# A change to a kernel

A Trainium2 kernel in raw Bass. Each change is traced through the code before it is run; then its result is given, and at the end why.

## The inputs

From the reference program:

~~~python
kernel_name = 'mk_conv_attn_hybrid_d4_conv_nchw128_r4_69c72a'
~~~

The reference program's inputs, by name, type and shape:

~~~text
x: float32 [4, 32, 16, 16]
L0_conv_wq: float32 [4, 32]
L0_conv_bq: float32 [4]
L0_conv_wk: float32 [4, 32]
L0_conv_bk: float32 [4]
L0_conv_wv: float32 [32, 32]
L0_conv_bv: float32 [32]
L0_conv_gamma: float32 [1]
L1_conv_gn_weight: float32 [32]
L1_conv_gn_bias: float32 [32]
L1_conv_w1: float32 [64, 32]
L1_conv_b1: float32 [64]
L1_conv_w2: float32 [32, 64]
L1_conv_b2: float32 [32]
L2_attn_Wq: float32 [32, 32]
L2_attn_Wk: float32 [32, 32]
L2_attn_Wv: float32 [32, 32]
L2_ffn_sigma: float32 [16]
L2_ffn_phi: float32 [1024, 16]
L2_ffn_M_u: float32 [4, 3, 32, 32]
L2_ffn_M_phi_plus: float32 [4, 16, 32, 32]
L2_ffn_M_phi_minus: float32 [4, 16, 32, 32]
L2_ffn_log_weights: float32 [4]
L2_ffn_gumbel: float32 [4]
L3_attn_mask: bool [4, 1024]
L3_attn_wq_w: float32 [512, 32]
L3_attn_wq_b: float32 [512]
L3_attn_wk_w: float32 [512, 32]
L3_attn_wk_b: float32 [512]
L3_attn_wv_w: float32 [512, 32]
L3_attn_wv_b: float32 [512]
L3_attn_dense_w: float32 [32, 512]
L3_attn_dense_b: float32 [32]
L3_ffn_router_w: float32 [32, 8]
L3_ffn_router_b: float32 [8]
L3_ffn_expert_w: float32 [8, 32, 32]
L3_ffn_expert_b: float32 [8, 32]
~~~

## The kernel

This version passes the check below. Parts that the changes do not touch are left out, as marked.

~~~python
from contextlib import ExitStack
import numpy as np
import concourse.bass as bass
from concourse import mybir
B, C, HW = 4, 32, 16
N = HW * HW
P = 128
NH = N // P
PAD = HW + 2
KN = 9
HEADS = 16
HG = HEADS // 4
KF = 16
NRES = 4
NE = 8
NE_SUM = 5
XA = 2 * (C + 1)
TAPS = 3
PH = 4
NA = N // PH
# ... lines 21 to 26 left out
AX = mybir.AxisListType.X
MAGIC = 12582912.0
# ... lines 29 to 31 left out
(COL_BQ, COL_BK, COL_GAMMA, COL_BV, COL_GNW, COL_GNB, COL_B1, COL_B2, COL_SIGMA,
 COL_COS, COL_SIN, COL_LOGW, COL_GUMBEL, COL_RES, COL_MCOS, COL_MSIN, COL_KVM, COL_QS, COL_QL, COL_KS, COL_KL,
 COL_WS, COL_WL, COL_ONE, COL_SGN, COL_FIRST, NCOL) = (
# ... lines 35 to 42 stand in the diff
    at, out = 0, {}
    for name, width in parts.items():
        out[name] = (at, at + width)
        at += width
    return out, at
P1, W1 = places(C1)
P2, W2 = places(C2)
P3, W3 = places(C3)
P4, W4 = places(C4)
WQ, WK, WE, WR, W3S = 0, 512, 1024, 1024 + NE * C, 1024 + NE * C + NE
def build(nc, x, w0, cols, c1, c2, c3, wqkv2, wmlp1, wmlp2, mstu, phi, mu,
          wva, dwbd, kone, denseb, w3, c4, out):
    with ExitStack() as ctx:
        def sb(name, shape, dt=F32):
            return ctx.enter_context(nc.sbuf_tensor(name, shape, dt))
        sems = {}
        def s(name):
            if name not in sems:
                sems[name] = ctx.enter_context(nc.semaphore(name))
            return sems[name]
        x_cl = sb("x_cl", [P, N])
        w0_sb = sb("w0_sb", [P, 3, P])
        col = sb("col", [P, NCOL])
        c1_sb = sb("c1_sb", [P, W1])
        c2_sb = sb("c2_sb", [P, W2])
        c3_sb = sb("c3_sb", [P, W3])
        c4_sb = sb("c4_sb", [P, W4])
        wqkv2_sb = sb("wqkv2_sb", [P, 3, P])
# ... lines 71 to 79 left out
        w3_sb = sb("w3_sb", [P, W3S])
        def part(tile, table, name):
            return tile[:, table[name][0]:table[name][1]]
# ... lines 83 to 91 stand in the diff
        csd = part(c4_sb, P4, "csd")
        csy = part(c4_sb, P4, "csy")
        seld = part(c4_sb, P4, "seld")
        sely = part(c4_sb, P4, "sely")
        ident_bf = sb("ident_bf", [P, P], BF16)
        ident_hf = sb("ident_hf", [P, P], F16)
# ... lines 98 to 103 stand in the diff
        vtok = sb("vtok", [P, NH, B, C])
        nmax = sb("nmax", [P, NH, B])
        psum = sb("psum", [P, NH, B])
        rgt = sb("rgt", [P, N])
        pr = sb("pr", [P, B, NH * N])
        pT = sb("pT", [P, B, NH, N])
        x0 = sb("x0", [P, N])
# ... lines 111 to 140 stand in the diff
        xe = sb("xe", [P, N])
        x1 = sb("x1", [P, N])
        sq = sb("sq", [P, N])
        rstd = sb("rstd", [P, N])
        xln = sb("xln", [P, N])
        w2_sb = sb("w2_sb", [P, P])
        g2 = sb("g2", [P, N])
        t2 = sb("t2", [P, N])
        wl = sb("wl", [P, 40])
# ... lines 150 to 152 left out
        gtap = sb("gtap", [P, 2, TROWS, 2, N], F16)
        big = sb("big", [P, PH * TBLK])
        ftap = big[:, :].bitcast(F16).rearrange("p (k c t) -> p k c t", k=2, c=PH)
        ftap_j = ftap[:, :, :, :].rearrange("p k c (m j) -> p k j (c m)", j=NA)
        ident_neg = sb("ident_neg", [P, P], F16)
# ... lines 158 to 164 left out
        xa = sb("xa", [P, NH, B, XA])
# ... lines 166 to 171 left out
        ksb = sb("ksb", [P, B * HG, 32])
# ... lines 173 to 175 left out
        r3 = sb("r3", [P, NH, B, 64], BF16)
# ... lines 177 to 183 left out
        xst = sb("xst", [P, NH * B, 4, C], F16)
        xs = sb("xs", [P, NH, B, P], F16)
        whi = sb("whi", [P, W3S], F16)
        wst = sb("wst", [P, W3S], F16)
        lg = sb("lg", [P, NH * B, NE])
# ... lines 189 to 196 stand in the diff
        x_out = sb("x_out", [P, N])
        ps = ctx.enter_context(nc.psum_tensor("ps", [P, 8, 512], F32))
# ... lines 199 to 212 stand in the diff
            ("in_phi", [(phi_sb, phi)]),
            ("in_mstu", [(mstu_sb, mstu), (mu_sb, mu)]),
            ("in_c", [(c2_sb, c2), (c3_sb, c3)]),
            ("in_d", [(wqkv2_sb, wqkv2)]),
# ... lines 217 to 220 left out
        first_loads = [
            ("in_cols", [(col, cols)]),
# ... lines 223 to 230 stand in the diff
        block = ctx.enter_context(nc.Block())
        @block.sync
        def _(sp):
            for name, group in loads:
# ... lines 235 to 249 stand in the diff
        @block.gpsimd
        def _(pool):
            g = nc.gpsimd
            g.memset(ones_bf[:, :], 1.0).then_inc(s("filled"), 1)
            pool_count = [0]
            def step(ins):
                pool_count[0] += 1
                ins.then_inc(s("pool_step"), 1)
                pool.wait_ge(s("pool_step"), pool_count[0])
            pool.wait_ge(s("in_cols"), landed["in_cols"])
            pool.wait_ge(s("in_phi"), landed["in_phi"])
            phases = phi_sb[:, :].rearrange("p (q s j) -> p q s j", q=2, s=2)
            step(g.tensor_tensor(phases, phases, col[:, None, COL_SGN:COL_SGN + 2, None].broadcast_to([P, 2, 2, NA]), ALU.mult))
            soft, hard, mix = wl[:, 4:8], wl[:, 0:4], wl[:, 20:24]
            pool.wait_ge(s("tap_weight"), 1)
            g.tensor_scalar(phim[:, :], phi_sb[:, :], wl[:, 14:15], None, ALU.mult).then_inc(s("phim"), 1)
            g.memset(gtap[:, :, :, 0, 0::NA], 0.0).then_inc(s("filled"), 1)
            pool.wait_ge(s("in_b"), landed["in_b"])
            g.tensor_scalar(ident_neg[:, :], ident, -1.0, None, ALU.mult).then_inc(s("filled"), 1)
            pool.wait_ge(s("in_mstu"), landed["in_mstu"])
            step(g.tensor_scalar(wl[:, 24:28], mix, TAP_SCALE, None, ALU.mult))
            step(g.tensor_tensor(muw[:, :, :], mu_sb[:, :, :], wl[:, 24:28, None].broadcast_to([P, NRES, 8 * TAPS]),
# ... lines 272 to 278 stand in the diff
            g.memset(xst[:, :, 3, 0:2], 1.0).then_inc(s("filled"), 1)
            g.memset(r3[:, :, :, :], 0.0).then_inc(s("filled"), 1)
            g.tensor_copy(ident_bf[:, :], ident).then_inc(s("filled"), 1)
            g.tensor_copy(ident_hf[:, :], ident).then_inc(s("filled"), 1)
            for h in range(NH):
# ... lines 284 to 290 stand in the diff
            step(g.tensor_tensor(segw[:, :, :], seg, hard[:, :, None].broadcast_to([P, NRES, NA]), ALU.mult))
            step(g.tensor_tensor(segw[:, 0:2, :], segw[:, 0:2, :], segw[:, 2:4, :], ALU.add))
            g.tensor_tensor(segm[:, :], segw[:, 0, :], segw[:, 1, :], ALU.add).then_inc(s("segm"), 1)
            pool.wait_ge(s("dstat"), 1)
            g.tensor_scalar(cnt[:, :], absd[:, :], dstat[:, 1:2], dstat[:, 4:5], ALU.subtract, ALU.mult
# ... lines 296 to 301 stand in the diff
                            ).then_inc(s("w3"), 1)
            for h in range(NH):
                pool.wait_ge(s("xlt"), h + 1)
                src = xlt[:, B * h:B * h + B, :]
                g.tensor_scalar(xa[:, h, :, 0:C], src, col[:, COL_COS + h:COL_COS + h + 1], None, ALU.mult)
                g.tensor_scalar(xa[:, h, :, C + 1:2 * C + 1], src, col[:, COL_SIN + h:COL_SIN + h + 1], None, ALU.mult
                                ).then_inc(s("xa"), 1)
        @block.scalar
        def _(act):
            a = nc.scalar
            step_count = [0]
            def step(ins):
                step_count[0] += 1
                ins.then_inc(s("act_step"), 1)
                act.wait_ge(s("act_step"), step_count[0])
            def ln_tail(nth, center_ps, var_ps):
                act.wait_ge(s("ln_center"), 2 * nth - 1)
                a.activation(sq[:, :], center_ps, ACT.Square).then_inc(s("ln_sq"), 1)
# ... lines 320 to 342 left out
            def taps_low(n):
# ... lines 344 to 346 left out
            def taps_late(k):
                rows = gtap[:, k, :, :, :].rearrange("p g w (r j) -> p g w r j", r=PH)
                act.wait_ge(s("taps_high" if k == 0 else "taps_low"), 4)
                a.activation(rows[:, :, 0, :, 1:NA], rows[:, :, 1, :, 0:NA - 1], ACT.Copy).then_inc(s("taps_late"), 1)
# ... lines 351 to 361 left out
            a.activation(k0[:, :], bank(7, 0, N), ACT.Identity, bias=col[:, COL_BK:COL_BK + 1]).then_inc(s("k0"), 1)
            act.wait_ge(s("v0_ps"), 1)
            a.activation(vtok[:, :, :, :].rearrange("p h b c -> p (h b c)"), bank(5, 0, N), ACT.Copy).then_inc(s("v0"), 1)
            act.wait_ge(s("gbv"), 1)
            a.activation(xg[:, :], x_cl[:, :], ACT.Identity, bias=wl[:, 30:31]).then_inc(s("xg"), 1)
            for b in range(B):
                act.wait_ge(s("nmax0"), b + 1)
                for h in range(NH):
                    ins = a.activation(pr[:, b, N * h:N * h + N], sc_bank[:, b, h, :], ACT.Exp,
                                       bias=nmax[:, h, b:b + 1], accum_out=psum[:, h, b:b + 1])
                ins.then_inc(s("p0"), 1)
            act.wait_ge(s("pT0_ps"), 4)
            a.activation(pT[:, 3, 1, :], bank(2, 0, N), ACT.Copy).then_inc(s("pT0_b"), 1)
            act.wait_ge(s("rex_ps"), 1)
            a.activation(rgt[:, :], bank(4, 0, N), ACT.Copy, scale=col[:, COL_GAMMA:COL_GAMMA + 1]).then_inc(s("rgt"), 1)
            taps_high(0)
            taps_high(1)
            act.wait_ge(s("gn_stat"), 1)
            act.wait_ge(s("eps_ready"), 1)
# ... lines 381 to 412 stand in the diff
            ln_tail(1, bank(6, 0, N), bank(6, 256, 512))
            act.wait_ge(s("v2_ps"), 1)
            a.activation(vtok[:, :, :, :].rearrange("p h b c -> p (h b c)"), bank(7, 0, N), ACT.Copy).then_inc(s("v2"), 1)
            for b in range(B):
                act.wait_ge(s("nmax2"), b + 1)
                for h in range(NH):
                    ins = a.activation(pr[:, b, 128 * h:128 + 256 * h], bank(b, 128 * h, 128 + 256 * h), ACT.Exp,
                                       bias=nmax[:, h, b:b + 1], accum_out=psum[:, h, b:b + 1])
                ins.then_inc(s("p2"), 1)
            act.wait_ge(s("pT2_ps"), 4)
            a.activation(pT[:, 3, 1, 0:128], bank(2, 0, 128), ACT.Copy).then_inc(s("pT2_b"), 1)
            act.wait_ge(s("rex_ps"), 2)
            a.activation(rgt[:, :], bank(5, 0, N), ACT.Copy).then_inc(s("rgt"), 1)
            ln_tail(2, bank(6, 0, N), bank(6, 256, 512))
            act.wait_ge(s("u4_ps"), 2)
            a.activation(u4[:, 0, :, :].rearrange("p b (h a) -> p h b a", h=2),
                         bank(7, 0, 256).rearrange("p (h b a) -> p h b a", h=2, b=B), ACT.Copy).then_inc(s("u4"), 1)
            act.wait_ge(s("w3"), 1)
            a.activation(whi[:, :], w3_sb[:, :], ACT.Copy, scale=col[:, COL_WS:COL_WS + 1]).then_inc(s("whi"), 1)
# ... lines 432 to 460 left out
        def _(dve):
            v = nc.vector
            chain_count = [0]
            def small(ins):
                chain_count[0] += 1
                ins.then_inc(s("small"), 1)
                dve.wait_ge(s("small"), chain_count[0])
# ... lines 468 to 516 left out
            for b in range(B):
                dve.wait_ge(s("s0"), b + 1)
                v.tensor_reduce(nmax[:, :, b], sc_bank[:, b, :, :], AX, ALU.max, negate=True).then_inc(s("nmax0"), 1)
            for b in range(B):
                if b == 3:
                    dve.wait_ge(s("p0"), B)
                    v.reciprocal(psum[:, :, :], psum[:, :, :]).then_inc(s("prob0"), 1)
# ... lines 524 to 529 left out
            v.tensor_tensor(gy[:, :], bank(6, 0, N), rgt[:, :], ALU.mult).then_inc(s("x0a"), 1)
            dve.wait_ge(s("x0a"), 1)
            dve.wait_ge(s("xg"), 1)
            small(v.tensor_tensor(x0[:, :], gy[:, :], xg[:, :], ALU.add))
            small(v.bn_stats(st6[:, :], x0[:, :]))
# ... lines 535 to 622 stand in the diff
            dve.wait_ge(s("enh"), 1)
            small(v.tensor_tensor(xe[:, :], enh[:, :], x0[:, :], ALU.add))
            dve.wait_ge(s("hid_ps"), 2)
            v.tensor_scalar(hid[:, 1, :], bank(0, 0, N), col[:, COL_B1:COL_B1 + 1], 0.0, ALU.add, ALU.max
                            ).then_inc(s("hid_b"), 1)
            dve.wait_ge(s("mlp_ps"), 1)
            v.scalar_tensor_tensor(out=x1[:, :], in0=bank(5, 0, N), scalar=col[:, COL_B2:COL_B2 + 1], in1=xe[:, :],
                                   op0=ALU.add, op1=ALU.add).then_inc(s("x1"), 1)
# ... lines 631 to 633 left out
            for b in range(B):
                dve.wait_ge(s("s2"), b + 1)
                v.tensor_reduce(nmax[:, 0, b:b + 1], bank(b, 0, 128), AX, ALU.max, negate=True)
                v.tensor_reduce(nmax[:, 1, b:b + 1], bank(b, 128, 384), AX, ALU.max, negate=True).then_inc(s("nmax2"), 1)
            for b in range(B):
                if b == 3:
                    dve.wait_ge(s("p2"), B)
                    v.reciprocal(psum[:, :, :], psum[:, :, :]).then_inc(s("prob2"), 1)
# ... lines 642 to 716 left out
                v.tensor_copy(parts[2], dv).then_inc(s("r3"), 1)
# ... lines 718 to 766 left out
        def _(pe):
            t = nc.tensor
            def keep_clock(n, free):
                for _ in range(n):
                    t.matmul(bank(free), ones_bf[:, 0:P], ones_bf[:, :], start=True, stop=True)
# ... lines 772 to 823 left out
            def tap_recent(n):
                t.matmul(bank(tap_banks[n]).rearrange("p (g r j) -> p g r j", g=2, r=PH)[:, :, 0:TAPS, 0], ident,
                         mumix[:, 6 * n:6 * n + 6].rearrange("p (g l) -> p g l", g=2), start=False, stop=False,
                         skip_group_check=True).then_inc(s("tap_ps"), 1)
            def tap_rest(n):
                pe.wait_ge(s("taps_high"), n + 1)
                t.matmul(bank(tap_banks[n]).rearrange("p (g t) -> p g t", g=2), ident_neg[:, :], gtap[:, 0, 2 * n:2 * n + 2, 1, :],
                         start=False, stop=True, skip_group_check=True).then_inc(s("tap_rest"), 1)
# ... lines 832 to 836 left out
            def turn0(b):
                pe.wait_ge(s("p0"), b + 1)
                for m in range(NH):
                    for h in range(NH):
                        k, lo = (2, 128 * h) if b == 3 and m == 1 else (turned[b], 256 * m + 128 * h)
# ... lines 842 to 867 left out
            pe.wait_ge(s("filled"), filled["ident_neg"])
            tap_rest(0)
# ... lines 870 to 921 stand in the diff
            for j in range(2):
                t.matmul(bank(4 - 4 * j, 0, N), wmlp1_sb[:, j, :], enh[:, :], start=True, stop=True
# ... lines 924 to 930 left out
            pe.wait_ge(s("filled"), filled["causal_bf"])
            pe.wait_ge(s("filled"), filled["ident_bf"])
            for b in range(B):
                for k in range(2):
                    t.matmul(bank(b, 256 * k, 256 * k + 128), ident_bf[:, :], causal_bf[:, :], start=(k == 0), stop=False,
                             skip_group_check=True)
            keep_clock(8, 7)
            pe.wait_ge(s("w2"), 1)
# ... lines 939 to 945 left out
            for b in range(B):
                t.matmul(bank(b, 0, 128), strip(g2, b, 0, 128), strip(xln, b, 0, 128), start=False, stop=False,
                         skip_group_check=True)
            for b in range(B):
                t.matmul(bank(b, 128, 384), strip(g2, b, 128, 256), strip(xln, b), start=False, stop=True,
                         skip_group_check=True).then_inc(s("s2"), 1)
# ... lines 952 to 1111 left out
            for bp in range(2):
                pe.wait_ge(s("ycs"), bp + 1)
                for h in range(NH):
                    c0 = 128 * h + 64 * bp
                    mm = t.matmul(bank(4, c0, c0 + 64), ycs[:, bp, 128 * h:128 * h + 128], sely, start=False, stop=True,
                                  skip_group_check=True)
# ... lines 1118 to 1134 left out
            for h in range(NH):
# ... lines 1136 to 1139 left out
                if h == 1:
                    pe.wait_ge(s("esum"), 1)
                    mm = t.matmul(bank(6, 0, 128), esum[:, :], ident, start=False, stop=True)
                mm.then_inc(s("fin_ps"), 1)
def blocks(m):
    m = np.asarray(m)
    r, c = m.shape
    o = np.zeros((4 * r, 4 * c), m.dtype)
    for b in range(4):
        o[b * r:(b + 1) * r, b * c:(b + 1) * c] = m
    return o
def constants():
# ... lines 1152 to 1172 stand in the diff
    selr = np.zeros((2, 64, HG, 4, 32), f)
    for k in range(3):
        for hd in range(HEADS):
            selr[:, 16 * k + hd, hd // 4, hd % 4, :] = 1
    c3 = np.concatenate([np.broadcast_to(seg.reshape(1, -1), (P, NRES * NA)), selr.reshape(P, -1)], 1)
    pos = f(1.57) * np.arange(N, dtype=f) / f(N)
    rows = np.arange(P)
    trig = np.stack([np.cos(pos), np.sin(pos)]).astype(f)
    strip = rows % 32
# ... lines 1182 to 1188 left out
    return dict(
        c1=c1, c2=c2, c3=c3, c4=c4,
        kone=kone,
        cols=dict(cos=np.cos(pos).reshape(NH, P).T, sin=np.sin(pos).reshape(NH, P).T,
# ... lines 1193 to 1220 left out
    cols = _np.concatenate([
        strips(qpad(a["L0_conv_bq"])), strips(qpad(a["L0_conv_bk"])), row(a["L0_conv_gamma"]),
        strips(a["L0_conv_bv"]), strips(a["L1_conv_gn_weight"]), strips(a["L1_conv_gn_bias"]),
        _np.tile(a["L1_conv_b1"], 2)[:, None], strips(a["L1_conv_b2"]),
        _np.tile(a["L2_ffn_sigma"], 8)[:, None], kc["cos"], kc["sin"],
        row(a["L2_ffn_log_weights"]), row(a["L2_ffn_gumbel"]), kc["res"], kc["mcos"], kc["msin"], kc["kvm"], kc["split"],
# ... lines 1227 to 1260 left out
~~~

## The check

Each version is built for the chip and then run in the instruction-level simulator with its race detector on. The run must end, and the outputs must be finite and agree with the reference within bounds. A version can fail by a data race, a semaphore race, a deadlock, NaN or inf, wrong values, a read of memory that it has not written, or a refusal by the build. The simulator fills memory that was never written with NaN and refuses most reads of bytes that still belong to an earlier tile.

## Change 1, to the kernel above

~~~diff
--- before.py
+++ after.py
@@ -35,8 +35,9 @@
     0, 1, 2, 3, 4, 5, 6, 7, 8, 9, 11, 13, 17, 21, 25, 26, 27, 31, 32, 33, 34, 35, 36, 37, 38, 40, 44)
 TROWS = C // PH
 TBLK = TROWS * N
-C1 = dict(ident=128, center=128, mean=128, bo=4)
-C2 = dict(lap=NH * N, lower=KN * KN, rankoff=NE + 2, pair=128, causal=128)
+C1 = dict(ident=128, center=128, mean=128)
+C2 = dict(lapc=C, lapn=C, slide=2 * C - B, rank9=NH * KN * B, counts=NH * NH * KN * B, rankoff=NE + 2, pair=128,
+          causal=128)
 C4 = dict(csd=N, csy=N, seld=HEADS, sely=2 * C)
 C3 = dict(seg=NRES * NA, selr=HG * 128)
 def places(parts):
@@ -83,9 +84,9 @@
         ident = part(c1_sb, P1, "ident")
         center = part(c1_sb, P1, "center")
         meanw = part(c1_sb, P1, "mean")
-        bo = part(c1_sb, P1, "bo")
-        lap = part(c2_sb, P2, "lap").rearrange("p (h n) -> p h n", h=NH)
-        lower = part(c2_sb, P2, "lower").rearrange("p (j k) -> p j k", j=KN)
+        lapc = part(c2_sb, P2, "lapc")
+        lapn = part(c2_sb, P2, "lapn")
+        slide = part(c2_sb, P2, "slide")
         rankoff = part(c2_sb, P2, "rankoff")
         pairw = part(c2_sb, P2, "pair")
         seg = part(c3_sb, P3, "seg").rearrange("p (i a) -> p i a", i=NRES)
@@ -98,6 +99,10 @@
         causal_bf = sb("causal_bf", [P, P], BF16)
         selr_bf = sb("selr_bf", [P, HG, P], BF16)
         ones_bf = sb("ones_bf", [P, 512], BF16)
+        ident_bn = sb("ident_bn", [P, P], BF16)
+        rank9_bf = sb("rank9_bf", [P, NH * KN * B], BF16)
+        counts_bf = sb("counts_bf", [B, NH, NH * KN * B], BF16)
+        cnt_bf = sb("cnt_bf", [B, N], BF16)
         q0 = sb("q0", [P, N])
         k0 = sb("k0", [P, N])
         xg = sb("xg", [P, N])
@@ -111,30 +116,26 @@
         st6 = sb("st6", [P, 6])
         st2 = sb("st2", [P, 2])
         rs = sb("rs", [P, 2])
+        yp = sb("yp", [P, PAD, PAD])
+        sqp = sb("sqp", [P, PAD, PAD])
         y3 = sb("y3", [P, 3, PAD, HW])
-        sq3 = sb("sq3", [P, 3, PAD, HW])
-        ptc = sb("ptc", [P, NH, P])
-        prod = sb("prod", [P, 8, NH, P])
-        gst6 = sb("gst6", [P, 6])
-        gmv = sb("gmv", [P, 2])
-        gme = sb("gme", [P, 2])
+        pd = sb("pd", [P, 4, PAD, PAD])
+        sums = sb("sums", [P, N])
+        prod = sb("prod", [P, 6, NH, P])
+        gme = sb("gme", [P, 1])
         gmu = sb("gmu", [P, 8])
         gy = sb("gy", [P, N])
-        av = sb("av", [P, NH, B])
         absd = sb("absd", [B, N])
         dstat = sb("dstat", [B, 8])
         cnt = sb("cnt", [B, N])
-        rk = sb("rk", [P, KN, NH * B])
-        n2 = sb("n2", [P, KN, NH * B])
-        rn = sb("rn", [P, KN, NH * B])
-        nt = sb("nt", [P, KN, NH * B])
-        sim = sb("sim", [P, KN, NH * B])
-        dot = sb("dot", [P, KN, NH * B])
-        ge = sb("ge", [P, KN, KN, NH * B])
-        gd = sb("gd", [P, KN, KN, NH * B])
-        rank = sb("rank", [P, KN, NH * B])
-        wts = sb("wts", [P, KN, NH * B])
-        wsum = sb("wsum", [P, NH * B])
+        n2 = sb("n2", [P, NH, KN * B])
+        rn = sb("rn", [P, NH, KN * B])
+        nt = sb("nt", [P, NH, KN * B])
+        near = sb("near", [P, NH, KN * B])
+        sim = sb("sim", [P, NH, KN * B])
+        ge = sb("ge", [P, KN - 1, NH, (KN - 1) * B], BF16)
+        wts = sb("wts", [P, NH, KN * B])
+        wsum = sb("wsum", [P, NH, B])
         wprod = sb("wprod", [P, KN, NH, P])
         enh = sb("enh", [P, N])
         hid = sb("hid", [P, 2, N])
@@ -189,8 +190,7 @@
         lm = sb("lm", [P, NH * B])
         lx = sb("lx", [P, NH * B, NE])
         ge4 = sb("ge4", [P, NH * B, NE, NE])
-        gd4 = gd[:, :, :, :].rearrange("p j k g -> p (j k g)")[:, 0:NH * B * NE * NE].rearrange(
-            "p (g j k) -> p g j k", j=NE, k=NE)
+        gd4 = sb("gd4", [P, NH * B, NE, NE])
         rank4 = sb("rank4", [P, NH * B, NE])
         eprod = wprod[:, 0:NE]
         esum = sb("esum", [P, P])
@@ -199,14 +199,25 @@
         def bank(i, lo=0, hi=512):
             return ps[:, i, lo:hi]
         sc_bank = ps[:, 0:4, :].rearrange("p b (h n) -> p b h n", h=NH)
-        n2_ps = bank(5, 256, 328).rearrange("p (k h b) -> p k h b", k=KN, h=NH)
-        av_ps = bank(4, 256, 264).rearrange("p (h b) -> p h b", h=NH)
+        turned_sums = bank(5, 0, N).rearrange("p (h n) -> p h n", h=NH)
+        gpair_ps = bank(5, 256, 257)
+        rank_ps = bank(5, 288, 360).rearrange("p (h n) -> p h n", h=NH)
+        ptc = bank(7, 256, 512).rearrange("p (h n) -> p h n", h=NH)
         pt = ps[:, 0:4, :].rearrange("p b (k n) -> p (b k) n", k=4).rearrange("p (k h) n -> p k h n", h=NH)
         turned = (4, 7, 0, 1)
         nbr = [(dy, dx) for dy in (-1, 0, 1) for dx in (-1, 0, 1)]
-        def shifted(tile, dy, dx, h=None):
-            rows = slice(1 + dy, 1 + dy + HW) if h is None else slice(1 + dy + 8 * h, 9 + dy + 8 * h)
-            return tile[:, 1 + dx, rows, :].rearrange("p r c -> p (r c)")
+        around = ((0, 1), (1, 0), (1, 1), (1, -1))
+        pt_order = (0, 1, 2, 3, 6, 7, 4, 5)
+        def shifted(tile, dy, dx):
+            return tile[:, 1 + dy:1 + dy + HW, 1 + dx:1 + dx + HW]
+        def compact(dy, dx, h):
+            return y3[:, 1 + dx, 1 + dy + 8 * h:9 + dy + 8 * h, :].rearrange("p r c -> p (r c)")
+        def sums_of(n):
+            return turned_sums[:, :, C:4 * C].rearrange("p h (q n) -> p h q n", q=3)[:, :, :, 3 * B * n:3 * B * n + 3 * B]
+        def by_row(tile):
+            return tile[:, :, :].rearrange("p h (q n) -> p h q n", q=3)
+        def flat(tile):
+            return tile[:, :, :].rearrange("p h n -> p (h n)")
         loads = [
             ("in_x", [(x_cl, x)]),
             ("in_b", [(c1_sb, c1)]),
@@ -223,8 +234,8 @@
             ("in_w0", [(w0_sb, w0)]),
         ]
         landed = {name: 16 * len(group) for name, group in loads + first_loads}
-        order = ["ones_bf", "gtap", "ident_neg", "ge", "ge4", "ksb", "xst0", "xst", "r3",
-                 "ident_bf", "ident_hf", "xa0", "xa", "causal_bf", "selr_bf"]
+        order = ["ones_bf", "gtap", "ident_neg", "ge4", "ksb", "xst0", "xst", "r3",
+                 "ident_bf", "ident_hf", "xa0", "xa", "ident_bn", "rank9_bf", "counts_bf", "causal_bf", "selr_bf"]
         filled = {name: n + 1 for n, name in enumerate(order)}
         def full(t):
             return t[tuple(slice(None) for _ in t.shape)]
@@ -235,15 +246,16 @@
                 for dst, src in group:
                     sp.dma_start(full(dst), src).then_inc(s(name), 16)
             sp.wait_ge(s("taps_low"), 4)
-            for r in range(PH):
-                if r == 1:
+            for part_rows, parts in ((range(1), (0, 1)), (range(1, PH), (0,)), (range(1, PH), (1,))):
+                if part_rows[0]:
                     sp.wait_ge(s("filled"), filled["gtap"])
-                    sp.wait_ge(s("taps_late"), 2)
-                for c in range(PH):
-                    src = gtap[32 * c:32 * c + 32, :, :, :, :].rearrange("p k g w t -> p k g (w t)")
-                    for k in range(2):
-                        sp.dma_start(ftap[32 * r:32 * r + 32, k, c, :].rearrange("p (g t) -> p g t", g=TROWS),
-                                     src[:, k, :, N - NA * r:2 * N - NA * r]).then_inc(s("ftap"), 16)
+                    sp.wait_ge(s("taps_late"), parts[0] + 1)
+                for r in part_rows:
+                    for c in range(PH):
+                        src = gtap[32 * c:32 * c + 32, :, :, :, :].rearrange("p k g w t -> p k g (w t)")
+                        for k in parts:
+                            sp.dma_start(ftap[32 * r:32 * r + 32, k, c, :].rearrange("p (g t) -> p g t", g=TROWS),
+                                         src[:, k, :, N - NA * r:2 * N - NA * r]).then_inc(s("ftap"), 16)
             sp.wait_ge(s("x_out"), NH)
             sp.dma_start(out, x_out[:, :]).then_inc(s("out"), 16)
             sp.wait_ge(s("out"), 16)
@@ -272,7 +284,6 @@
                                  ALU.mult))
             step(g.tensor_tensor(muw[:, 0:2, :], muw[:, 0:2, :], muw[:, 2:4, :], ALU.add))
             g.tensor_tensor(mumix[:, :], muw[:, 0, :], muw[:, 1, :], ALU.add).then_inc(s("mumix"), 1)
-            g.memset(ge[:, :, :, :], 0.0).then_inc(s("filled"), 1)
             g.memset(ge4[:, :, :, :], 0.0).then_inc(s("filled"), 1)
             g.memset(ksb[:, :, :], 0.0).then_inc(s("filled"), 1)
             g.memset(xst[:, :, 3, 2:C], 0.0).then_inc(s("filled"), 1)
@@ -284,7 +295,11 @@
                 g.tensor_copy(xa[:, h, :, C], col[:, COL_COS + h:COL_COS + h + 1].broadcast_to([P, B]))
                 g.tensor_copy(xa[:, h, :, 2 * C + 1], col[:, COL_SIN + h:COL_SIN + h + 1].broadcast_to([P, B])
                               ).then_inc(s("filled"), 1)
+            g.tensor_scalar(ident_bn[:, :], ident, -1.0, None, ALU.mult).then_inc(s("filled"), 1)
             pool.wait_ge(s("in_c"), landed["in_c"])
+            g.tensor_copy(rank9_bf[:, :], part(c2_sb, P2, "rank9")).then_inc(s("filled"), 1)
+            g.tensor_copy(counts_bf[:, :, :], part(c2_sb, P2, "counts")[0:B, :].rearrange("p (h n) -> p h n", h=NH)
+                          ).then_inc(s("filled"), 1)
             g.tensor_copy(causal_bf[:, :], part(c2_sb, P2, "causal")).then_inc(s("filled"), 1)
             g.tensor_copy(selr_bf[:, :, :], part(c3_sb, P3, "selr").rearrange("p (a n) -> p a n", a=HG)
                           ).then_inc(s("filled"), 1)
@@ -296,6 +311,8 @@
                             ).then_inc(s("cnt"), 1)
             pool.wait_ge(s("cnt"), 1)
             g.tensor_scalar(cnt[:, :], cnt[:, :], 7.0, MAGIC, ALU.mult, ALU.add).then_inc(s("cnt"), 1)
+            pool.wait_ge(s("cnt"), 2)
+            g.tensor_scalar(cnt_bf[:, :], cnt[:, :], -MAGIC, None, ALU.add).then_inc(s("cnt"), 1)
             pool.wait_ge(s("in_g"), landed["in_g"])
             pool.wait_ge(s("enh"), 1)
             g.tensor_scalar(w3_sb[:, WQ:WE], w3_sb[:, WQ:WE], col[:, COL_ONE:COL_ONE + 1], None, ALU.add
@@ -381,32 +398,34 @@
             step(a.activation(rs[:, 0:1], st2[:, 1:2], ACT.Ln, bias=wl[:, 31:32]))
             a.activation(rs[:, 1:2], rs[:, 0:1], ACT.Exp, scale=-0.5).then_inc(s("gn_rstd"), 1)
             taps_high(2)
+            act.wait_ge(s("y_pad"), 3)
+            a.activation(sqp[:, :, :], yp[:, :, :], ACT.Square).then_inc(s("ysq"), 1)
+            for dx in range(3):
+                a.activation(y3[:, dx, :, :], yp[:, :, dx:dx + HW], ACT.Copy).then_inc(s("y3"), 1)
             taps_low(0)
+            act.wait_ge(s("lap_ps"), 1)
+            a.activation(absd[:, :], ps[0:B, 4, 0:N], ACT.Abs).then_inc(s("absd"), 1)
+            act.wait_ge(s("sums_ps"), 1)
+            a.activation(sums[:, :], bank(4, 0, N), ACT.Copy).then_inc(s("sums"), 1)
             taps_high(3)
-            act.wait_ge(s("ptc_ps"), 1)
-            a.activation(ptc[:, :, :].rearrange("p h n -> p (h n)"), bank(5, 0, N), ACT.Copy).then_inc(s("ptc"), 1)
+            act.wait_ge(s("n2"), 1)
+            step(a.activation(flat(nt), flat(n2), ACT.Ln, scale=float(2 ** 40)))
+            a.activation(flat(rn), flat(nt), ACT.Exp, scale=-0.5, bias=wl[:, 29:30]).then_inc(s("rn0"), 1)
             taps_low(1)
             taps_low(2)
+            act.wait_ge(s("sim"), 1)
+            a.activation(flat(wts), flat(sim), ACT.Exp).then_inc(s("simexp"), 1)
             taps_low(3)
-            act.wait_ge(s("y_pad"), 6)
-            a.activation(sq3[:, :, :, :], y3[:, :, :, :], ACT.Square).then_inc(s("ysq"), 1)
+            taps_late(0)
+            act.wait_ge(s("gpair_ps"), 1)
+            step(a.activation(gmu[:, 3:4], gpair_ps, ACT.Ln, bias=wl[:, 31:32]))
+            step(a.activation(gmu[:, 4:5], gmu[:, 3:4], ACT.Exp, scale=-0.5))
+            step(a.activation(gmu[:, 5:6], gmu[:, 4:5], ACT.Copy, scale=col[:, COL_GNW:COL_GNW + 1]))
+            a.activation(gy[:, :].rearrange("p (r c) -> p r c", c=HW), shifted(yp, 0, 0), ACT.Identity,
+                         scale=gmu[:, 5:6], bias=col[:, COL_GNB:COL_GNB + 1]).then_inc(s("gy"), 1)
             act.wait_ge(s("w2_ps"), 1)
-            a.activation(w2_sb[:, :], bank(6, 0, P), ACT.Copy, scale=float(C) ** -0.5).then_inc(s("w2"), 1)
-            taps_late(0)
-            act.wait_ge(s("lap_ps"), 1)
-            a.activation(absd[:, :], ps[0:B, 4, 0:N], ACT.Abs).then_inc(s("absd"), 1)
+            a.activation(w2_sb[:, :], bank(4, 256, 384), ACT.Copy, scale=float(C) ** -0.5).then_inc(s("w2"), 1)
             taps_late(1)
-            act.wait_ge(s("n2"), 1)
-            step(a.activation(nt[:, :, :], n2[:, :, :], ACT.Ln, scale=float(2 ** 40)))
-            a.activation(rn[:, :, :], nt[:, :, :], ACT.Exp, scale=-0.5, bias=wl[:, 29:30]).then_inc(s("rn0"), 1)
-            act.wait_ge(s("gvar"), 1)
-            step(a.activation(gmu[:, 3:4], gmu[:, 2:3], ACT.Ln, bias=wl[:, 31:32]))
-            a.activation(gmu[:, 4:5], gmu[:, 3:4], ACT.Exp, scale=-0.5).then_inc(s("grstd"), 1)
-            act.wait_ge(s("sim"), 1)
-            a.activation(wts[:, :, :], sim[:, :, :], ACT.Exp).then_inc(s("simexp"), 1)
-            act.wait_ge(s("gab"), 1)
-            a.activation(gy[:, :], shifted(y3, 0, 0), ACT.Identity,
-                         scale=gmu[:, 5:6], bias=gmu[:, 7:8]).then_inc(s("gy"), 1)
             act.wait_ge(s("hid_ps"), 1)
             act.wait_ge(s("in_e"), landed["in_e"])
             a.activation(hid[:, 0, :], bank(4, 0, N), ACT.Relu, bias=col[:, COL_B1:COL_B1 + 1]).then_inc(s("hid_a"), 1)
@@ -535,88 +554,58 @@
             v.bn_aggr(st2[:, :], st6[:, :]).then_inc(s("gn_stat"), 1)
             dve.wait_ge(s("gn_stat"), 1)
             dve.wait_ge(s("gn_rstd"), 1)
-            v.tensor_scalar(shifted(y3, 0, 0), x0[:, :], st2[:, 0:1], rs[:, 1:2], ALU.subtract, ALU.mult
-                            ).then_inc(s("y_pad"), 1)
+            v.tensor_scalar(shifted(yp, 0, 0), x0[:, :].rearrange("p (r c) -> p r c", c=HW), st2[:, 0:1], rs[:, 1:2],
+                            ALU.subtract, ALU.mult).then_inc(s("y_pad"), 1)
             dve.wait_ge(s("y_pad"), 1)
-            img = y3[:, 1, 1:1 + HW, :]
-            v.tensor_copy(y3[:, 0, 1:1 + HW, 1:HW], img[:, :, 0:HW - 1]).then_inc(s("y_pad"), 1)
-            v.tensor_copy(y3[:, 2, 1:1 + HW, 0:HW - 1], img[:, :, 1:HW]).then_inc(s("y_pad"), 1)
-            v.tensor_copy(y3[:, 0, 1:1 + HW, 0:1], img[:, :, 1:2]).then_inc(s("y_pad"), 1)
-            v.tensor_copy(y3[:, 2, 1:1 + HW, HW - 1:HW], img[:, :, HW - 2:HW - 1]).then_inc(s("y_pad"), 1)
-            dve.wait_ge(s("y_pad"), 5)
-            v.tensor_copy(y3[:, :, 0::PAD - 1, :], y3[:, :, 2::PAD - 5, :]).then_inc(s("y_pad"), 1)
-            dve.wait_ge(s("y_pad"), 6)
-            dve.wait_ge(s("av_ps"), 1)
-            v.tensor_scalar(av[:, :, :], av_ps, 1.0 / C, None, ALU.mult).then_inc(s("av"), 1)
-            small(v.bn_stats(gst6[:, :], shifted(y3, 0, 0)))
-            small(v.bn_aggr(gmv[:, :], gst6[:, :]))
-            v.tensor_copy(gme[:, 0:1], gmv[:, 0:1])
-            v.scalar_tensor_tensor(out=gme[:, 1:2], in0=gmv[:, 0:1], scalar=gmv[:, 0:1], in1=gmv[:, 1:2],
-                                   op0=ALU.mult, op1=ALU.add).then_inc(s("gme"), 1)
-            dve.wait_ge(s("ptc"), 1)
-            for j in range(4):
-                dve.wait_ge(s("pt_ps"), 2 * j + 2)
-                v.tensor_tensor(prod[:, 2 * j:2 * j + 2, :, :].rearrange("p k h n -> p k (h n)"),
-                                pt[:, 2 * j:2 * j + 2, :, :].rearrange("p k h n -> p k (h n)"),
-                                ptc[:, :, :].rearrange("p h n -> p (h n)")[:, None, :].broadcast_to([P, 2, N]), ALU.mult
-                                ).then_inc(s("prod"), 1)
-            prodc = prod[:, :, :, :].rearrange("p k h (b c) -> p (k h b) c", b=B)
-            for j in (0, 1):
-                dve.wait_ge(s("prod"), 2 * j + 2)
-                v.tensor_reduce(dot[:, 5 * j:5 * j + 4, :].rearrange("p k g -> p (k g)"),
-                                prodc[:, 32 * j:32 * j + 32, :], AX, ALU.add).then_inc(s("dot"), 1)
+            v.tensor_copy(yp[:, 1:1 + HW, 0::PAD - 1], yp[:, 1:1 + HW, 2::PAD - 5]).then_inc(s("y_pad"), 1)
+            dve.wait_ge(s("y_pad"), 2)
+            v.tensor_copy(yp[:, 0::PAD - 1, :], yp[:, 2::PAD - 5, :]).then_inc(s("y_pad"), 1)
+            dve.wait_ge(s("y_pad"), 3)
+            for n, (dy, dx) in enumerate(around):
+                rows = slice(1 - dy, 1 + HW)
+                lo, hi = (1, HW + 2) if dx < 0 else (1 - dx, 1 + HW)
+                v.tensor_tensor(pd[:, n, rows, lo:hi], yp[:, rows, lo:hi],
+                                yp[:, 1:1 + HW + dy, lo + dx:hi + dx], ALU.mult).then_inc(s("prod"), 1)
+            v.scalar_tensor_tensor(out=gme[:, :], in0=st2[:, 1:2], scalar=rs[:, 1:2], in1=rs[:, 1:2],
+                                   op0=ALU.mult, op1=ALU.mult).then_inc(s("gme"), 1)
             dve.wait_ge(s("absd"), 1)
             v.tensor_reduce(dstat[:, 0:1], absd[:, :], AX, ALU.max)
+            dve.wait_ge(s("turned_ps"), 1)
+            v.tensor_scalar(by_row(n2), sums_of(0), 1e-24, None, ALU.max).then_inc(s("n2"), 1)
             small(v.tensor_reduce(dstat[:, 1:2], absd[:, :], AX, ALU.min))
             small(v.tensor_tensor(dstat[:, 2:3], dstat[:, 0:1], dstat[:, 1:2], ALU.subtract))
             small(v.tensor_scalar(dstat[:, 3:4], dstat[:, 2:3], 1e-8, None, ALU.add))
             v.reciprocal(dstat[:, 4:5], dstat[:, 3:4]).then_inc(s("dstat"), 1)
-            dve.wait_ge(s("n2_ps"), 1)
-            n2p = n2_ps.rearrange("p k h b -> p k (h b)")
-            v.tensor_scalar(n2[:, :, :], n2p, 1e-24, None, ALU.max).then_inc(s("n2"), 1)
-            v.tensor_copy(dot[:, 4, :], n2p[:, 4, :]).then_inc(s("dot"), 1)
-            dve.wait_ge(s("gpair_ps"), 1)
-            small(v.tensor_copy(gmu[:, 0:2], bank(4, 272, 274)))
-            small(v.tensor_tensor(gmu[:, 6:7], gmu[:, 0:1], gmu[:, 0:1], ALU.mult))
-            v.tensor_tensor(gmu[:, 2:3], gmu[:, 1:2], gmu[:, 6:7], ALU.subtract).then_inc(s("gvar"), 1)
             dve.wait_ge(s("rn0"), 1)
-            small(v.scalar_tensor_tensor(out=nt[:, :, :], in0=n2[:, :, :], scalar=-0.5, in1=rn[:, :, :],
-                                         op0=ALU.mult, op1=ALU.mult))
-            small(v.tensor_tensor(nt[:, :, :], nt[:, :, :], rn[:, :, :], ALU.mult))
-            small(v.scalar_tensor_tensor(out=n2[:, :, :], in0=nt[:, :, :], scalar=1.5, in1=rn[:, :, :],
-                                         op0=ALU.add, op1=ALU.mult))
-            dve.wait_ge(s("dot"), 3)
-            small(v.tensor_tensor(sim[:, :, :], dot[:, :, :], n2[:, :, :], ALU.mult))
-            v.tensor_tensor(sim[:, :, :], sim[:, :, :], n2[:, 4:5, :].broadcast_to([P, KN, NH * B]), ALU.mult
-                            ).then_inc(s("sim"), 1)
-            dve.wait_ge(s("sim"), 1)
-            dve.wait_ge(s("filled"), filled["ge"])
+            small(v.scalar_tensor_tensor(out=flat(nt), in0=flat(n2), scalar=-0.5, in1=flat(rn), op0=ALU.mult, op1=ALU.mult))
+            small(v.tensor_tensor(flat(nt), flat(nt), flat(rn), ALU.mult))
+            small(v.scalar_tensor_tensor(out=flat(n2), in0=flat(nt), scalar=1.5, in1=flat(rn), op0=ALU.add, op1=ALU.mult))
+            small(v.tensor_tensor(by_row(near), sums_of(1), by_row(n2), ALU.mult))
+            v.tensor_tensor(sim[:, :, :].rearrange("p h (k b) -> p h k b", b=B),
+                            near[:, :, :].rearrange("p h (k b) -> p h k b", b=B),
+                            n2[:, :, None, 4 * B:5 * B].broadcast_to([P, NH, KN, B]), ALU.mult).then_inc(s("sim"), 1)
             for d in range(1, KN):
-                pairs = ge[:, :, :, :].rearrange("p j k g -> p (j k) g")[:, d:(KN - d) * KN:KN + 1, :]
-                compare = v.tensor_tensor(pairs, sim[:, 0:KN - d, :], sim[:, d:KN, :], ALU.is_ge)
-            small(compare)
-            small(v.tensor_tensor(gd[:, :, :, :], ge[:, :, :, :], ge[:, :, :, :].rearrange("p j k g -> p k j g"),
-                                  ALU.subtract))
-            dve.wait_ge(s("grstd"), 1)
-            small(v.tensor_tensor(gmu[:, 5:6], gmu[:, 4:5], col[:, COL_GNW:COL_GNW + 1], ALU.mult))
-            small(v.tensor_tensor(gmu[:, 6:7], gmu[:, 0:1], gmu[:, 5:6], ALU.mult))
-            v.tensor_tensor(gmu[:, 7:8], col[:, COL_GNB:COL_GNB + 1], gmu[:, 6:7], ALU.subtract).then_inc(s("gab"), 1)
-            small(v.tensor_reduce(rank[:, :, :], gd[:, :, :, :].rearrange("p j k g -> p k g j"), AX, ALU.add))
-            dve.wait_ge(s("cntT_ps"), 1)
-            small(v.tensor_scalar(wsum[:, :], bank(4, 256, 264), -MAGIC, None, ALU.add))
-            small(v.tensor_tensor(rk[:, :, :], wsum[:, None, :].broadcast_to([P, KN, NH * B]),
-                                  rankoff[:, 0:KN, None].broadcast_to([P, KN, NH * B]), ALU.add))
-            small(v.tensor_tensor(rank[:, :, :], rank[:, :, :], rk[:, :, :], ALU.is_le))
+                v.tensor_tensor(ge[:, d - 1, :, 0:(KN - d) * B], near[:, :, 0:(KN - d) * B], near[:, :, d * B:KN * B],
+                                ALU.is_ge).then_inc(s("ge"), 1)
             dve.wait_ge(s("simexp"), 1)
-            small(v.tensor_tensor(wts[:, :, :], wts[:, :, :], rank[:, :, :], ALU.mult))
-            small(v.tensor_reduce(wsum[:, :], wts[:, :, :].rearrange("p k g -> p g k"), AX, ALU.add))
-            small(v.reciprocal(wsum[:, :], wsum[:, :]))
-            small(v.tensor_tensor(wts[:, :, :], wts[:, :, :], wsum[:, None, :].broadcast_to([P, KN, NH * B]), ALU.mult))
-            for k in range(KN):
-                src = ptc if k == 4 else pt[:, k - (k > 4), :, :]
-                v.tensor_tensor(wprod[:, k, :, :].rearrange("p h (b c) -> p (h b) c", b=B),
-                                src[:, :, :].rearrange("p h (b c) -> p (h b) c", b=B),
-                                wts[:, k, :, None].broadcast_to([P, NH * B, C]), ALU.mult).then_inc(s("wprod"), 1)
+            dve.wait_ge(s("rank_ps"), 1)
+            small(v.scalar_tensor_tensor(out=wts[:, :, :], in0=rank_ps, scalar=0.5, in1=wts[:, :, :],
+                                         op0=ALU.is_le, op1=ALU.mult))
+            small(v.tensor_reduce(wsum[:, :, :], wts[:, :, :].rearrange("p h (k b) -> p h b k", b=B), AX, ALU.add))
+            small(v.reciprocal(wsum[:, :, :], wsum[:, :, :]))
+            wkb = wts[:, :, :].rearrange("p h (k b) -> p h k b", b=B)
+            small(v.tensor_tensor(wkb, wkb, wsum[:, :, None, :].broadcast_to([P, NH, KN, B]), ALU.mult))
+            for n, i in enumerate(pt_order):
+                k = i + (i > 3)
+                dve.wait_ge(s("pt_ps"), n + 1)
+                v.tensor_tensor(wprod[:, k, :, :].rearrange("p h (b c) -> p h b c", b=B),
+                                pt[:, i, :, :].rearrange("p h (b c) -> p h b c", b=B),
+                                wkb[:, :, k, :, None].broadcast_to([P, NH, B, C]), ALU.mult).then_inc(s("wprod"), 1)
+                if n == 5:
+                    dve.wait_ge(s("ptc_ps"), 1)
+                    v.tensor_tensor(wprod[:, 4, :, :].rearrange("p h (b c) -> p h b c", b=B),
+                                    ptc.rearrange("p h (b c) -> p h b c", b=B),
+                                    wkb[:, :, 4, :, None].broadcast_to([P, NH, B, C]), ALU.mult).then_inc(s("wprod"), 1)
             dve.wait_ge(s("att1_ps"), 1)
             dve.wait_ge(s("gy"), 1)
             v.tensor_tensor(enh[:, :], bank(7, 0, N), gy[:, :], ALU.add).then_inc(s("enh"), 1)
@@ -870,52 +859,82 @@
             tap_product(3)
             tap_recent(3)
             tap_rest(1)
+            tap_rest(2)
             pe.wait_ge(s("y_pad"), 1)
+            pe.wait_ge(s("in_c"), landed["in_c"])
+            def laplace(n):
+                dy, dx = ((0, 0), (0, 1), (0, -1), (1, 0), (-1, 0))[n]
+                rows, cols = slice(max(0, -dy), HW - max(0, dy)), slice(max(0, -dx), HW - max(0, dx))
+                src = yp[:, 1 + rows.start + dy:1 + rows.stop + dy, 1 + cols.start + dx:1 + cols.stop + dx]
+                dst = ps[0:C, 4, 0:N].rearrange("p (r c) -> p r c", c=HW)[:, rows, cols]
+                mm = t.matmul(dst, lapc if n == 0 else lapn, src, start=(n == 0), stop=(n == 4), tile_position=(0, 0),
+                              skip_group_check=True)
+                if n == 4:
+                    mm.then_inc(s("lap_ps"), 1)
+            def channel_sum(n, k, src):
+                q, j = 1 + k // 3, 3 * n + k % 3
+                return t.matmul(ps[C * q:C * q + C, 4, 0:N], slide[:, C - B - B * j:2 * C - B - B * j], src,
+                                start=(n == 0 and k % 3 == 0), stop=(n == 1), tile_position=(0, C * q),
+                                skip_group_check=True)
+            laplace(0)
+            laplace(1)
+            pe.wait_ge(s("ysq"), 1)
+            for j in range(3):
+                for q in range(3):
+                    dy, dx = nbr[3 * q + j]
+                    channel_sum(0, 3 * q + j, shifted(sqp, dy, dx))
+                laplace(j + 2)
+            channel_sum(1, 4, shifted(sqp, 0, 0))
+            for n, (dy, dx) in enumerate(around):
+                pe.wait_ge(s("prod"), n + 1)
+                k = 3 * (dy + 1) + dx + 1
+                channel_sum(1, k, shifted(pd[:, n, :, :], 0, 0))
+                mm = channel_sum(1, 8 - k, shifted(pd[:, n, :, :], -dy, -dx))
+            mm.then_inc(s("sums_ps"), 1)
+            tap_rest(3)
+            pe.wait_ge(s("gme"), 1)
             pe.wait_ge(s("taps_low"), 1)
-            for h in range(NH):
-                mm = t.transpose(bank(5, 128 * h, 128 * h + 128), shifted(y3, 0, 0, h), ident)
+            t.matmul(gpair_ps, pairw, gme[:, :], start=True, stop=True, skip_group_check=True).then_inc(s("gpair_ps"), 1)
+            pe.wait_ge(s("sums"), 1)
+            for h in range(NH):
+                mm = t.transpose(turned_sums[:, h, :], sums[:, 128 * h:128 * h + 128], ident)
+            mm.then_inc(s("turned_ps"), 1)
+            def neighbour(i):
+                dy, dx = nbr[i + (i > 3)]
+                for h in range(NH):
+                    mm = t.transpose(pt[:, i, h, :], compact(dy, dx, h), ident)
+                mm.then_inc(s("pt_ps"), 1)
+            pe.wait_ge(s("y3"), 3)
+            for i in pt_order[0:6]:
+                neighbour(i)
+            pe.wait_ge(s("in_d"), landed["in_d"])
+            t.matmul(bank(4, 256, 384), wqkv2_sb[:, 0, :], wqkv2_sb[:, 1, :], start=True, stop=True,
+                     skip_group_check=True).then_inc(s("w2_ps"), 1)
+            pe.wait_ge(s("taps_low"), 2)
+            for h in range(NH):
+                mm = t.transpose(ptc[:, h, :], compact(0, 0, h), ident)
             mm.then_inc(s("ptc_ps"), 1)
-            for h in range(NH):
-                mm = t.matmul(av_ps[:, h, :], shifted(y3, 0, 0, h), bo, start=True, stop=True)
-            mm.then_inc(s("av_ps"), 1)
-            tap_rest(2)
-            tap_rest(3)
-            pe.wait_ge(s("y_pad"), 6)
-            for k, (dy, dx) in enumerate(nbr[:4] + nbr[5:]):
-                if k == 4:
-                    pe.wait_ge(s("taps_low"), 4)
-                for h in range(NH):
-                    mm = t.transpose(pt[:, k, h, :], shifted(y3, dy, dx, h), ident)
-                mm.then_inc(s("pt_ps"), 1)
-            pe.wait_ge(s("in_d"), landed["in_d"])
-            t.matmul(bank(6, 0, P), wqkv2_sb[:, 0, :], wqkv2_sb[:, 1, :], start=True, stop=True,
-                     skip_group_check=True).then_inc(s("w2_ps"), 1)
-            pe.wait_ge(s("av"), 1)
-            pe.wait_ge(s("in_c"), landed["in_c"])
-            for h in range(NH):
-                mm = t.matmul(ps[0:B, 4, 0:N], av[:, h, :], lap[:, h, :], start=(h == 0), stop=(h == NH - 1))
-            mm.then_inc(s("lap_ps"), 1)
-            pe.wait_ge(s("ysq"), 1)
-            pe.wait_ge(s("ptc"), 1)
-            for k, (dy, dx) in enumerate(nbr):
-                for h in range(NH):
-                    mm = t.matmul(n2_ps[:, k, h, :], shifted(sq3, dy, dx, h), bo, start=True, stop=True)
-            mm.then_inc(s("n2_ps"), 1)
-            pe.wait_ge(s("gme"), 1)
-            pe.wait_ge(s("absd"), 1)
-            t.matmul(bank(4, 272, 274), pairw, gme[:, :], start=True, stop=True).then_inc(s("gpair_ps"), 1)
-            pe.wait_ge(s("cnt"), 2)
-            pe.wait_ge(s("gvar"), 1)
-            for h in range(NH):
-                mm = t.transpose(bank(4, 256 + B * h, 260 + B * h), cnt[:, 128 * h:128 * h + 128], ident[0:B, 0:B])
-            mm.then_inc(s("cntT_ps"), 1)
-            keep_clock(12, 5)
+            pe.wait_ge(s("filled"), filled["counts_bf"])
+            t.matmul(rank_ps, ident_bf[:, :], rank9_bf[:, :], start=True, stop=False, skip_group_check=True)
+            for d in range(1, KN):
+                pe.wait_ge(s("ge"), d)
+                pairs = ge[:, d - 1, :, 0:(KN - d) * B]
+                t.matmul(rank_ps[:, :, d * B:KN * B], ident_bf[:, :], pairs, start=False, stop=False, skip_group_check=True)
+                t.matmul(rank_ps[:, :, 0:(KN - d) * B], ident_bn[:, :], pairs, start=False, stop=False,
+                         skip_group_check=True)
+            pe.wait_ge(s("cnt"), 3)
+            for h in range(NH):
+                mm = t.matmul(rank_ps, cnt_bf[:, 128 * h:128 * h + 128], counts_bf[:, h, :], start=False, stop=(h == 1),
+                              skip_group_check=True)
+            mm.then_inc(s("rank_ps"), 1)
             pe.wait_ge(s("taps_low"), 4)
+            for i in pt_order[6:8]:
+                neighbour(i)
             for k in range(KN):
                 pe.wait_ge(s("wprod"), k + 1)
                 for h in range(NH):
-                    mm = t.matmul(bank(7, 128 * h, 128 * h + 128), wprod[:, k, h, :], ident, start=(k == 0 and h == 0),
-                                  stop=(k == KN - 1), skip_group_check=True)
+                    mm = t.matmul(bank(7, 128 * h, 128 * h + 128), wprod[:, (0, 1, 2, 3, 7, 8, 4, 5, 6)[k], h, :], ident,
+                                  start=(k == 0 and h == 0), stop=(k == KN - 1), skip_group_check=True)
             mm.then_inc(s("att1_ps"), 1)
             pe.wait_ge(s("in_e"), landed["in_e"])
             pe.wait_ge(s("enh"), 1)
@@ -1152,21 +1171,20 @@
     f = np.float32
     eye = np.eye(P, dtype=f)
     ones = np.kron(np.eye(4, dtype=f), np.ones((32, 32), f))
-    c1 = np.concatenate([eye, eye - ones / f(C), ones / f(C), np.kron(np.eye(4, dtype=f), np.ones((32, 1), f))], 1)
-    lap = np.zeros((N, N), f)
-    for r in range(HW):
-        for c in range(HW):
-            lap[r * HW + c, r * HW + c] = 4
-            for dr, dc in ((0, 1), (0, -1), (1, 0), (-1, 0)):
-                if 0 <= r + dr < HW and 0 <= c + dc < HW:
-                    lap[(r + dr) * HW + c + dc, r * HW + c] = -1
-    lower = (np.arange(KN)[:, None] < np.arange(KN)[None, :]).astype(f)
+    c1 = np.concatenate([eye, eye - ones / f(C), ones / f(C)], 1)
+    bo = np.kron(np.eye(4, dtype=f), np.ones((32, 1), f))
+    pad = np.zeros((P, C - B), f)
+    rank9 = np.tile(np.repeat(KN - 1 - np.arange(KN, dtype=f), B), NH)
+    counts = np.zeros((P, NH, NH, KN, B), f)
+    for h in range(NH):
+        for b in range(B):
+            counts[b, h, h, :, b] = -1
     rankoff = np.arange(NE + 2, dtype=f) - 8
     pair = np.kron(np.eye(64, dtype=f), np.full((2, 2), 0.5, f))
     i = np.arange(P)
     c2 = np.concatenate([
-        lap.reshape(NH, P, N).transpose(1, 0, 2).reshape(P, -1),
-        np.broadcast_to(lower.reshape(1, -1), (P, KN * KN)),
+        bo * f(4 / C), pad, bo * f(-1 / C), pad, pad, bo, pad,
+        np.broadcast_to(rank9, (P, rank9.size)), counts.reshape(P, -1),
         np.broadcast_to(rankoff, (P, NE + 2)), pair,
         np.where(i[None, :] > i[:, None], MASKED, 0).astype(f)], 1)
     seg = np.stack([(np.arange(NA) < NA >> k) for k in range(NRES)]).astype(f) / f(TAP_SCALE)
~~~

### Trace

1. The diff, hunk by hunk.
- Constants: `C1` loses `bo`; `C2` gains `lapc`, `lapn`, `slide`, `rank9`, `counts`.
- Tiles: `yp`, `sqp`, `pd`, `sums`, `near`, bf16 `ident_bn`, `rank9_bf`, `counts_bf`, `cnt_bf`, bf16 `ge`. `ptc` leaves SBUF for bank 7, columns 256:512. `gd4` gets its own tile.
- PSUM: bank 5 holds `turned_sums` 0:256, `gpair_ps` 256:257, `rank_ps` 288:360. Bank 4 holds laplace and channel sums, then w2 at 256:384.
- `order`: `ge` leaves, three names enter.
- SP: the ftap DMAs are split by part.
- Pool: three fills, `cnt` reaches 3.
- ACT: square, `y3`, `sums`, logs, `gy` and w2 are reordered.
- DVE: padding, four products, bf16 comparisons, `wprod` in `pt_order`.
- PE: `laplace`, `channel_sum`, transposes, rank by matmul.
- `constants()`: new c2 table.

2. Table widths. c2 is 4+28, 4+28, 28+4+28, 72, 144, 10, 128, 128. `C2` says 32, 32, 60, 72, 144, 10, 128, 128. Equal. `slide[:, 28-4j:60-4j]` puts `bo` at columns 4j..4j+3; j=0 gives 0..3, j=5 starts at 8 and gives 20..23. Inside 32.

3. Padding. `0::PAD - 1` is 0, 17 and `2::PAD - 5` is 2, 15. The row copy waits `y_pad` 2, so the corners are taken from finished columns. `sqp` and `y3` wait 3, so no unwritten byte is read. `laplace(0)` and `laplace(1)` touch only interior pixels after `y_pad` 1; columns 0 and 17 are disjoint from them. The other laplace terms follow `ysq`.

4. Products. For n=0 (0,1): rows 1..16, columns 0..16 are written; reads take columns 1..16 and 0..15. For n=2 (1,1): rows 0..16, columns 0..16; the shifted read takes 0..15 in each. For n=3 (1,-1): columns 1..17 are written, and the shifted read takes rows 0..15, columns 2..17. k is 5, 7, 8, 6 with partners 3, 1, 0, 2, and 4 comes from the square. All nine are covered.

5. Bits in bank 4. The first `channel_sum` in quadrants 1, 2, 3 uses k = 0, 3, 6, each with `start`. The Trainium skill's PSUM page makes the clear per bank and quadrant, so laplace in quadrant 0 survives. ACT reads quadrant 0 for `absd` while PE writes quadrants 1..3. That page says different quadrants of a bank do not collide. Closed.

6. Rank arithmetic. For j<k the comparison adds to k and subtracts from j, and `rank9` supplies 8-j. `counts` subtracts cnt, then `is_le` 0.5 keeps rank ≤ cnt. Same rule as before. Integers this small are exact in bf16. Dropping the positive centre norm from `near` keeps the order. The GroupNorm variance is var·rstd² with zero mean, averaged by `pairw`. No wrong value here.

7. Fills and counts. Pool order after the edit, behind ones_bf, gtap and ident_neg: ge4, ksb, xst0, xst, r3, ident_bf, ident_hf, xa0, xa, ident_bn, rank9_bf, counts_bf, causal_bf, selr_bf. It matches `order`. PE waits `counts_bf`, which covers the two before it. `cnt` rises 1, 2, 3 in a chain, and PE waits 3.

8. Deadlock? `sums_ps` precedes `tap_rest(3)`, and ACT reaches `taps_high(3)` after `sums`. `n2` needs `turned_ps`, which needs `sums`. `ge` follows `sim`, which needs `rn0`. `taps_low` 4 follows `simexp`, which needs nothing later on PE. `wprod` runs k=0,1,2,3,7,8,4,5,6 on both sides. No cycle in the printed lines.

9. Bank 7. Can PE write it while DVE reads `ptc`? PE, after `pe.wait_ge(s("taps_low"), 4)`, loops with `pe.wait_ge(s("wprod"), k + 1)` and writes `bank(7, 128 * h, 128 * h + 128)`. Trip 0 needs wprod 1. Trip 5 needs wprod 6, incremented by DVE's n=5 product. DVE's next instruction waits only `ptc_ps` 1, long met, and reads `ptc` = bank 7, columns 256:512, all 128 partitions. The same completion that lets PE's trip 5 write bank 7 comes just before this DVE read. PE's trip 6 waits wprod 7, but trips 0..5 have no wait on the read. The columns are disjoint, but the bank and all four quadrants are shared. The PSUM page says a TensorE write and a VectorE read on one bank and quadrant raise `PSUM_COLLISION` even at disjoint columns. Nothing orders the pair. The removed code read `ptc` from SBUF, so this exposure is new.

10. Bank 5, first pair. DVE reads `sums_of(1)` into `near` after `rn0` and three small ops. PE starts `t.matmul(rank_ps, ident_bf..., start=True)` after `taps_low` 2, `ptc` and `counts_bf`. ACT's `taps_low(1)` follows `rn0`, so n2's earlier read is covered, but `near`'s read is not. The first wait on `ge` comes after this matmul. Unordered on one bank. The start clears bits, not data, so the values would survive apart from the collision.

11. Bank 5, second pair. ACT reads `gpair_ps` after `taps_late(0)`. PE's rank matmuls wait `ge` and `cnt` only, and DVE's read of `rank_ps` waits `rank_ps` and `simexp`. Neither waits for ACT's read. Unordered too.

12. Bank 4, late. ACT's w2 read comes after `gy`. PE's `bank(4 - 4 * j, 0, N)` at j=0 waits `enh`, which waits `gy` but not w2. Unordered. Early bank 4 is sound: w2 is written after `pe.wait_ge(s("sums"), 1)`.

13. Tap banks. `tap_banks` is in left-out lines, so whether bank 3 is free for i=6, 7 cannot be settled and carries no weight.

14. Weighing. Arithmetic, fills and waits for progress hold. The removed code guarded disjoint columns of a bank: `absd` before gpair in bank 4, `ptc` before n2 in bank 5. The new code drops such guards. The strongest fault is step 9, since one increment releases both sides. Step 10 is met earlier. The forecast is a PSUM bank conflict, with some chance that the check does not count disjoint columns.

Verdict before the run: it fails with a data race (chance of passing: 30 in 100).

### Result

The version failed with a data race.

~~~text
PsumBankConflict: PSUM bank conflict (core 0): DVE READ(ps) and the earlier PE WRITE(ps) both use PSUM bank 5, partitions 0-31, and nothing orders them: the earlier instruction is PE instruction #106 and engine DVE is only synchronized with PE instructions through #90.
Prior Instruction I-886 :  PE Matmult wait:S[filled]>=15 out=[dt.float32@ps_set+2848:[[4096, 128], [1, 72]]] in=[dt.bfloat16@rank9_bf_set:[[72, 128], [1, 72]], dt.bfloat16@ident_bf_set:[[128, 128], [1, 128]]] start_tensor_calc=True stop_tensor_calc=False tile_size=(128, 128) tile_position=(0, 0) 
Current Instruction I-477 : DVE TensorTensor wait:S[small]>=20 out=[dt.float32@near_set:[[72, 128], [1, 72]]] in=[dt.float32@ps_set+2604:[[4096, 128], [128, 2], [32, 3], [1, 12]], dt.float32@n2_set:[[72, 128], [1, 72]]] op=AluOpType.mult  update:S[small]++1
~~~

## Trying a fix

Step 10 found it: PE #106 is the starting `rank_ps` matmul, I-477 the `near` read, in bank 5. PE must wait for `sim`. Steps 9, 11 and 12 get order too, as does bank 2, where `pt_ps` 7 admits DVE before the second neighbour is written.

~~~diff
--- before.py
+++ after.py
@@ -410,4 +410,6 @@
             taps_high(3)
             act.wait_ge(s("n2"), 1)
+            act.wait_ge(s("gpair_ps"), 1)
+            step(a.activation(gmu[:, 3:4], gpair_ps, ACT.Ln, bias=wl[:, 31:32]))
             step(a.activation(flat(nt), flat(n2), ACT.Ln, scale=float(2 ** 40)))
             a.activation(flat(rn), flat(nt), ACT.Exp, scale=-0.5, bias=wl[:, 29:30]).then_inc(s("rn0"), 1)
@@ -418,6 +420,4 @@
             taps_low(3)
             taps_late(0)
-            act.wait_ge(s("gpair_ps"), 1)
-            step(a.activation(gmu[:, 3:4], gpair_ps, ACT.Ln, bias=wl[:, 31:32]))
             step(a.activation(gmu[:, 4:5], gmu[:, 3:4], ACT.Exp, scale=-0.5))
             step(a.activation(gmu[:, 5:6], gmu[:, 4:5], ACT.Copy, scale=col[:, COL_GNW:COL_GNW + 1]))
@@ -596,15 +596,14 @@
             wkb = wts[:, :, :].rearrange("p h (k b) -> p h k b", b=B)
             small(v.tensor_tensor(wkb, wkb, wsum[:, :, None, :].broadcast_to([P, NH, KN, B]), ALU.mult))
+            dve.wait_ge(s("ptc_ps"), 1)
+            v.tensor_tensor(wprod[:, 4, :, :].rearrange("p h (b c) -> p h b c", b=B),
+                            ptc.rearrange("p h (b c) -> p h b c", b=B),
+                            wkb[:, :, 4, :, None].broadcast_to([P, NH, B, C]), ALU.mult).then_inc(s("wprod"), 1)
             for n, i in enumerate(pt_order):
                 k = i + (i > 3)
-                dve.wait_ge(s("pt_ps"), n + 1)
+                dve.wait_ge(s("pt_ps"), 2 * (n // 2) + 2)
                 v.tensor_tensor(wprod[:, k, :, :].rearrange("p h (b c) -> p h b c", b=B),
                                 pt[:, i, :, :].rearrange("p h (b c) -> p h b c", b=B),
                                 wkb[:, :, k, :, None].broadcast_to([P, NH, B, C]), ALU.mult).then_inc(s("wprod"), 1)
-                if n == 5:
-                    dve.wait_ge(s("ptc_ps"), 1)
-                    v.tensor_tensor(wprod[:, 4, :, :].rearrange("p h (b c) -> p h b c", b=B),
-                                    ptc.rearrange("p h (b c) -> p h b c", b=B),
-                                    wkb[:, :, 4, :, None].broadcast_to([P, NH, B, C]), ALU.mult).then_inc(s("wprod"), 1)
             dve.wait_ge(s("att1_ps"), 1)
             dve.wait_ge(s("gy"), 1)
@@ -916,4 +915,5 @@
             mm.then_inc(s("ptc_ps"), 1)
             pe.wait_ge(s("filled"), filled["counts_bf"])
+            pe.wait_ge(s("sim"), 1)
             t.matmul(rank_ps, ident_bf[:, :], rank9_bf[:, :], start=True, stop=False, skip_group_check=True)
             for d in range(1, KN):
@@ -934,8 +934,9 @@
                 pe.wait_ge(s("wprod"), k + 1)
                 for h in range(NH):
-                    mm = t.matmul(bank(7, 128 * h, 128 * h + 128), wprod[:, (0, 1, 2, 3, 7, 8, 4, 5, 6)[k], h, :], ident,
+                    mm = t.matmul(bank(7, 128 * h, 128 * h + 128), wprod[:, (4, 0, 1, 2, 3, 7, 8, 5, 6)[k], h, :], ident,
                                   start=(k == 0 and h == 0), stop=(k == KN - 1), skip_group_check=True)
             mm.then_inc(s("att1_ps"), 1)
             pe.wait_ge(s("in_e"), landed["in_e"])
+            pe.wait_ge(s("w2"), 1)
             pe.wait_ge(s("enh"), 1)
             for j in range(2):
~~~

`sim` follows the `near` read, so the rank matmul comes after it. ACT reads `gpair_ps` before `rn0`, which leads to `sim`. Reading `ptc` first makes `wprod` 1 cover bank 7; the tuple follows that order. `w2` guards bank 4, and waits in pairs guard bank 2. No printed wait closes a cycle. The risk left is `tap_banks` and other left-out uses of a bank. Chance of passing: 77 in 100.

The patched version passed the check.

The run confirms that the patched lines together pass; the patched version was not run on a chip. The wait on `sim` cures the reported fault. The rule asks only that the `near` read and the first rank matmul be ordered, and a wait that covers the `near` read alone would do that, so "must wait for `sim`" is stricter than needed: it also gives up the overlap with the product into `sim`, while the later rank matmuls waited for `ge` anyway. DVE now takes bank 2's neighbours as a pair. No run tested alone the hunks for banks 2, 4 and 7 or the moved `gpair_ps` read.

## Why change 1 failed

The Trainium skill's PSUM page gives the rule: two engines on one bank and quadrant need an order, even at disjoint columns. Before the change `pe.wait_ge(s("gvar"), 1)` held PE's next bank 5 writes, in `keep_clock(12, 5)`, until DVE had read `n2_ps`. By that page, overlapping accesses raise `PSUM_COLLISION` and mostly give readers wrong data. A chip would be harmed if the two overlap in time; not run.

The trace in hindsight. The forecast was right. Step 10 decided it, and step 14 rightly says that its pair is met earlier than step 9's. The result settles the doubt in step 14: the check does count disjoint columns. The faults of steps 9, 11 and 12 were not reported; the patched version orders each of those pairs. Step 14's reason for ranking step 9 first is wrong: no one increment releases both sides, since DVE's `ptc` read waits for `ptc_ps`, not for `wprod` 6, and PE's trip 0 needs only `wprod` 1. In step 11 "only" leaves out the waits on `filled` and `taps_low` that step 10 names; neither follows ACT's read, so that pair was unordered all the same. The trace passed over bank 2, where `pt_ps` 7 let DVE read before the second neighbour was written; no run reported that. Step 13 rested on left-out lines and said so; step 10's use of `taps_low` also leans on the partly hidden helper.

To carry over. When a new matmul output is placed in unused columns of a PSUM bank, list every other engine's read or write of that bank in the quadrants that the matmul writes, and find, for each, what orders it against every matmul of the group. For an access that is to come first, that is a wait before the first matmul, not a later one. A wait that covers the first read of a tile need not cover its second.
